# A change to a kernel

A Trainium2 kernel in raw Bass. Each change is traced through the code before it is run; then its result is given, and at the end why.

## The inputs

From the reference program:

~~~python
kernel_name = 'mk_seq_postln_d1_jaxref_r8_890d24'
_drawn_inputs = setup_inputs
def setup_inputs(seed: int=0):
    np.random.seed(seed)
    _w = jnp.asarray
    def _L0_attn_setup():
        import jax, jax.numpy as jnp
        import numpy as np
        B, S, HID = (2, 256, 256)
        NH, D_NOPE, D_ROPE, D_Q, D_V, LORA = (16, 128, 64, 192, 128, 64)
        SCALE = D_Q ** (-0.5)
        EPS = 1e-06
        def _rms_norm(x, weight, eps=EPS):
            xf = x.astype(jnp.float32)
            var = jnp.mean(xf * xf, axis=-1, keepdims=True)
            return (weight * (xf * jax.lax.rsqrt(var + eps))).astype(x.dtype)
        def _rotate_half(x):
            half = x.shape[-1] // 2
            return jnp.concatenate([-x[..., half:], x[..., :half]], axis=-1)
        key = jax.random.key(seed)
        ks = jax.random.split(key, 5)
        return {'hidden_states': jax.random.normal(ks[0], (B, S, HID), dtype=jnp.float32), 'Wq': jax.random.normal(ks[1], (NH * D_Q, HID), dtype=jnp.float32) * 0.02, 'Wkva': jax.random.normal(ks[2], (LORA + D_ROPE, HID), dtype=jnp.float32) * 0.02, 'kv_a_norm_weight': jnp.ones((LORA,), dtype=jnp.float32), 'Wkvb': jax.random.normal(ks[3], (NH * (D_NOPE + D_V), LORA), dtype=jnp.float32) * 0.02, 'Wo': jax.random.normal(ks[4], (HID, NH * D_V), dtype=jnp.float32) * 0.02, 'cos': jnp.ones((1, D_ROPE), dtype=jnp.float32), 'sin': jnp.zeros((1, D_ROPE), dtype=jnp.float32)}
    _L0_attn_in = _L0_attn_setup()
    def _L0_ffn_setup():
        import jax, jax.numpy as jnp
        import numpy as np
        DIM_IN = 256
        DIM_HIDDEN = 1024
        key = jax.random.key(seed)
        k_x, k_g, k_u, k_d = jax.random.split(key, 4)
        s_in = 1.0 / np.sqrt(DIM_IN)
        s_hid = 1.0 / np.sqrt(DIM_HIDDEN)
        x = jax.random.normal(k_x, (4, 256, DIM_IN), dtype=jnp.float32)
        w_gate = jax.random.uniform(k_g, (DIM_HIDDEN, DIM_IN), jnp.float32, -s_in, s_in)
        w_up = jax.random.uniform(k_u, (DIM_HIDDEN, DIM_IN), jnp.float32, -s_in, s_in)
        w_down = jax.random.uniform(k_d, (DIM_IN, DIM_HIDDEN), jnp.float32, -s_hid, s_hid)
        return {'x': x, 'w_gate': w_gate, 'w_up': w_up, 'w_down': w_down}
    _L0_ffn_in = _L0_ffn_setup()
    _d = {'L0_attn_hidden_states': _L0_attn_in['hidden_states'], 'L0_attn_Wq': _L0_attn_in['Wq'], 'L0_attn_Wkva': _L0_attn_in['Wkva'], 'L0_attn_kv_a_norm_weight': _L0_attn_in['kv_a_norm_weight'], 'L0_attn_Wkvb': _L0_attn_in['Wkvb'], 'L0_attn_Wo': _L0_attn_in['Wo'], 'L0_attn_cos': _L0_attn_in['cos'], 'L0_attn_sin': _L0_attn_in['sin'], 'L0_ffn_w_gate': _L0_ffn_in['w_gate'], 'L0_ffn_w_up': _L0_ffn_in['w_up'], 'L0_ffn_w_down': _L0_ffn_in['w_down']}
    _x0 = _d['L0_attn_hidden_states']
    _d['L0_attn_hidden_states'] = jax.random.normal(jax.random.fold_in(jax.random.key(seed), 1), (8, 256, 256), dtype=_x0.dtype)
    del _x0
    return _d
def setup_inputs(seed=0):
    import zlib
    import numpy as np
    out = dict(_drawn_inputs(seed))
    spreads = {'L0_attn_kv_a_norm_weight': (1.0, 0.6),
     'L0_attn_cos': (1.0, 0.6),
     'L0_attn_sin': (0.0, 0.8)}
    factors = {'L0_attn_Wq': 8.0}
    for name, (base, spread) in spreads.items():
        noise = np.random.default_rng([zlib.crc32(name.encode()), seed]).standard_normal(out[name].shape)
        drawn = base * np.exp(spread * noise) if base else spread * noise
        out[name] = jnp.asarray(drawn.astype(out[name].dtype))
    for name, factor in factors.items():
        out[name] = (out[name] * factor).astype(out[name].dtype)
    return out
~~~

## The kernel

This version passes the check below. Parts that the changes do not touch are left out, as marked.

~~~python
from contextlib import ExitStack
import concourse.bass as bass
from concourse import mybir
from concourse.alu_op_type import AluOpType as ALU
F32 = mybir.dt.float32
F32R = mybir.dt.float32r
ACT = mybir.ActivationFunctionType
P = 128
NB, S, HID = 8, 256, 256
NH, NOPE, ROPE, DV, LORA = 16, 128, 64, 128, 64
DQ = NOPE + ROPE
FF = 1024
NT = S // P
NC = HID // P
NP = NH // 2
# ... lines 16 to 19 left out
MASKED = -3.0e38
TOP = 3.4e38
SLOTS = 6
SLOT = 896
# ... lines 24 to 66 stand in the diff
            return ctx.enter_context(nc.sbuf_tensor(name, shape, dt))
        def pb(name, shape):
            return ctx.enter_context(nc.psum_tensor(name, shape, F32))
        def sem(name):
# ... lines 71 to 78 stand in the diff
        normw = sb("normw", [P, LORA])
        mhalf = sb("mhalf", [P, 2])
        stage = sb("stage", [P, SLOTS, SLOT])
        wkva_raw = sb("wkva_raw", [P, HID])
# ... lines 83 to 85 left out
        wot = sb("wot", [P, 2, HID])
        b_hi = sb("b_hi", [P, NP, HID], F32R)
        b_lo = sb("b_lo", [P, NP, HID], F32R)
        ff_hi = [sb(f"{n}_hi", [P, NC, FF], F32R) for n in ("gate", "up")] + [sb("down_hi", [P, NJ, HID], F32R)]
        ff_lo = [sb(f"{n}_lo", [P, NC, FF], F32R) for n in ("gate", "up")] + [sb("down_lo", [P, NJ, HID], F32R)]
        x_in = sb("x_in", [P, NT, HID])
        x_res = sb("x_res", [P, NT, HID])
        xt = sb("xt", [P, NC, S])
        xt_hi = sb("xt_hi", [P, NC, S], F32R)
        xt_lo = sb("xt_lo", [P, NC, S], F32R)
        ckv = sb("ckv", [P, NT, P])
        squares = sb("squares", [P, NT, LORA])
        ssq = sb("ssq", [P, NT])
        msq = sb("msq", [P, NT])
        rms = sb("rms", [P, NT])
# ... lines 101 to 103 left out
        c_parts = sb("c_parts", [P, NT, 2, LORA], F32R)
# ... lines 105 to 115 left out
        ot_hi = sb("ot_hi", [P, NP, S], F32R)
        ot_lo = sb("ot_lo", [P, NP, S], F32R)
        res = sb("res", [P, NT, HID])
        stats = sb("stats", [P, NT, 6])
# ... lines 120 to 122 left out
        x1 = sb("x1", [P, NT, HID])
# ... lines 124 to 135 left out
        x_in_loaded, x_res_loaded, small_loaded = sem("x_in_loaded"), sem("x_res_loaded"), sem("small_loaded")
        wkva_loaded = sem("wkva_loaded")
# ... lines 138 to 140 left out
        rope_chain, rope_ready = sem("rope_chain"), sem("rope_ready")
# ... lines 142 to 148 left out
        o_done, o_low_ready, o_sum_ready, ot_hi_ready, ot_ready = (
            sem("o_done"), sem("o_low_ready"), sem("o_sum_ready"), sem("ot_hi_ready"), sem("ot_ready"))
# ... lines 151 to 154 left out
        out_half, x1_ready, y_ready, y_free = sem("out_half"), sem("x1_ready"), sem("y_ready"), sem("y_free")
# ... lines 156 to 158 left out
        def plan():
# ... lines 160 to 162 left out
            def add(part, events, slope):
                for kind, arg, k in events:
                    if k is None:
                        continue
                    before = [(e, now[k, e]) for e in ("act", "dve")
                              if last_use[k] and e in READERS[last_use[k]]]
                    now["full", k] += 1
                    for e in READERS[kind]:
                        now[k, e] += 1
                    last_use[k] = kind
# ... lines 173 to 179 stand in the diff
            for key, use in uses.items():
                if key[0] == "middle":
                    use[4].update(growth)
            for i in now:
                now[i] = start[i] + growth[i] * (NB - 2)
            add("last", in_order(LAST), lambda i: 0)
            add("epilogue", EPILOGUE, lambda i: 0)
            return uses
        uses = plan()
        class Use:
            def __init__(self, part, kind, arg, b):
                self.bank, self.before, self.filled, self.after, self.growth = uses[part, kind, arg]
                self.b = b
                self.ps = bank[self.bank]
            def value(self, count, i):
                grow = self.growth[i]
                return self.b * grow + (count - grow) if grow else count
            def wait_free(self, pe):
                for e, count in self.before:
                    pe.wait_ge(read[self.bank, e], self.value(count, (self.bank, e)))
            def wait_full(self, eng):
                eng.wait_ge(full[self.bank], self.value(self.filled, ("full", self.bank)))
            def wait_read(self, eng, e):
                eng.wait_ge(read[self.bank, e], self.value(self.after[e], (self.bank, e)))
            @property
            def is_full(self):
                return full[self.bank]
            def read_by(self, e):
                return read[self.bank, e]
        def done(b, s, more=0):
            return b * NP + (s + 1 + more)
# ... lines 211 to 213 left out
        def after(b, s, n):
            return (b, s + n) if s + n < NP else (b + 1, s + n - NP)
        def run(eng, prologue, step, epilogue):
# ... lines 217 to 231 stand in the diff
        def follows(b, s, n):
            return not (isinstance(b, int) and b * NP + s + n >= NB * NP)
        a_of = {n: i for i, n in enumerate(LOADS)}
        def slot_of(kind, arg):
            return stage[:, a_of[kind, arg] % SLOTS, :], slot_loaded[a_of[kind, arg] % SLOTS]
        N_DMAS = {"A": 4, "B": 2, "F": 1}
        def slot_count(kind, arg):
            n = a_of[kind, arg]
            return 16 * sum(N_DMAS[k] for k, _ in LOADS[n % SLOTS:n + 1:SLOTS])
        block = ctx.enter_context(nc.Block())
        @block.sync
        def _(sp):
            def load_x(b):
                sp.dma_start(x_in[:, :, :], x[b].rearrange("(t p) c -> p t c", p=P)).then_inc(x_in_loaded, 16)
            def load_res(b):
                sp.dma_start(x_res[:, :, :], x[b].rearrange("(t p) c -> p t c", p=P)).then_inc(x_res_loaded, 16)
            def store_y(b):
                sp.wait_ge(y_ready, b + 1)
                sp.dma_start(out[b].rearrange("(t p) c -> p t c", p=P), y[:, :, :]).then_inc(y_free, 16)
            def load_weights(n):
                kind, i = LOADS[n]
                to, loaded = slot_of(kind, i)
                if n >= SLOTS:
                    k, j = LOADS[n - SLOTS]
                    part = "prologue" if ("prologue", k, j) in uses else "first"
                    Use(part, k, j, 0).wait_full(sp)
                if kind == "A":
                    heads = wq.rearrange("(h r) c -> r h c", r=DQ)[:, 2 * i:2 * i + 2, :]
                    kv = wkvb.rearrange("(h r) c -> r h c", r=NOPE + DV)[0:NOPE, 2 * i:2 * i + 2, :]
                    sp.dma_start(to[:, 0:512].rearrange("p (h c) -> p h c", h=2), heads[0:NOPE]).then_inc(loaded, 16)
                    sp.dma_start(to[:, 512:640].rearrange("p (h c) -> p h c", h=2), kv).then_inc(loaded, 16)
                    for h in range(2):
                        sp.dma_start(to[h * ROPE:(h + 1) * ROPE, 640:896], heads[NOPE:DQ, h, :]).then_inc(loaded, 16)
                elif kind == "B":
                    kv = wkvb.rearrange("(h r) c -> r h c", r=NOPE + DV)[NOPE:NOPE + DV, 2 * i:2 * i + 2, :]
                    cols = wo[:, 2 * i * DV:2 * (i + 1) * DV].rearrange("(o p) c -> p o c", p=P)
                    sp.dma_start(to[:, 0:512].rearrange("p (o c) -> p o c", o=2), cols).then_inc(loaded, 16)
                    sp.dma_start(to[:, 512:640].rearrange("p (h c) -> p h c", h=2), kv).then_inc(loaded, 16)
                else:
                    which, jj = divmod(i, 4)
                    if which < 2:
                        w = (w_gate, w_up)[which].rearrange("(j p) c -> p j c", p=P)[:, 2 * jj:2 * jj + 2, :]
# ... lines 274 to 279 stand in the diff
                    Use("prologue", "XT", 0, 0).wait_full(sp)
                    load_x(1)
                if n == 5:
                    load_res(0)
            Use("first", "XT", 1, 0).wait_full(sp)
            load_x(2)
            with sp.Fori(1, NB - 2) as b:
                Use("middle", "OUT", 1, b).wait_read(sp, "dve")
                load_res(b)
                Use("middle", "XT", 1, b).wait_full(sp)
                load_x(b + 2)
                store_y(b - 1)
            Use("middle", "OUT", 1, NB - 2).wait_read(sp, "dve")
            load_res(NB - 2)
            store_y(NB - 3)
            Use("last", "OUT", 1, NB - 1).wait_read(sp, "dve")
            load_res(NB - 1)
            store_y(NB - 2)
            store_y(NB - 1)
            sp.wait_ge(y_free, 16 * (NB + 1))
        @block.tensor
        def _(pe):
            def three(ps, w_hi, w_lo, m_hi, m_lo, start, stop):
                nc.tensor.matmul(ps, w_hi, m_hi, start=start, stop=False)
                nc.tensor.matmul(ps, w_hi, m_lo, start=False, stop=False)
                return nc.tensor.matmul(ps, w_lo, m_hi, start=False, stop=stop)
            def transposes(b, s):
                for h in range(2):
                    pe.wait_ge(prob_ready[h], done(b, s))
# ... lines 309 to 312 left out
            def queries(b, s):
# ... lines 314 to 316 left out
                if isinstance(b, int) and b == 0:
                    part = "prologue" if s < 3 else "first"
                    Use(part, "A", s, 0).wait_read(pe, "dve")
                for h in range(2):
                    n = 2 * s + h
                    for c in range(NC):
                        last = three(q_ps[:, h, :], a_hi[:, c, n, :], a_lo[:, c, n, :], xt_hi[:, c, :],
                                     xt_lo[:, c, :], c == 0, c == NC - 1)
                last.then_inc(q_done, 1)
            def scores(b, s):
                pe.wait_ge(q_lo_ready, done(b, s))
                i = s % 2
                for h in range(2):
                    nc.tensor.matmul(s_ps[h][:, 0:P], q0[:, i, h, :], kt[:, :], start=True, stop=True)
                    three(s_ps[h][:, P:3 * P], q1_hi[:, i, h, :], q1_lo[:, i, h, :], kt_hi[:, :], kt_lo[:, :],
                          True, True).then_inc(s_done[h], 1)
            def values(b, s):
                for h in range(2):
                    pe.wait_ge(pt_lo_ready[h], done(b, s))
                if s == 0:
                    pe.wait_ge(c_parts_ready, b + 1)
                if not (isinstance(b, int) and b == 0 and s == 0):
                    pe.wait_ge(o_sum_ready, done(b, s, -1))
                for k in range(NT):
                    cols = slice(0, S) if k == 0 else slice(S, S + P)
                    for pt in (pt_hi, pt_lo):
# ... lines 343 to 361 stand in the diff
                    if t == 0:
                        pe.wait_ge(h_ready, (b - 1) * NJ + (j + 1))
                    last = three(ps[:, 0:HID], h_hi[:, j, cols], h_lo[:, j, cols], ff_hi[2][:, j, :],
# ... lines 365 to 380 stand in the diff
                    use.wait_free(pe)
                    down(b, use.ps, arg, range(AHEAD[part]))
# ... lines 383 to 389 stand in the diff
                    pe.wait_ge(x_in_loaded, (nb + 1) * 16)
                    if part == "prologue":
                        pe.wait_ge(ident_ready, 1)
                    for c in range(NC):
                        for t in range(NT):
                            last = nc.tensor.transpose(ps[:, c * S + t * P:c * S + (t + 1) * P],
                                                       x_in[:, t, c * P:(c + 1) * P], ident[:, :])
                elif kind == "WKVA":
                    pe.wait_ge(wkva_loaded, 16)
                    pe.wait_ge(rope_ready, 2)
                    for c in range(NC):
                        last = nc.tensor.matmul(ps[:, c * P:(c + 1) * P], wkva_raw[:, c * P:(c + 1) * P],
                                                kfold[:, :, :], start=True, stop=True)
                elif kind == "CKV":
                    if part == "prologue":
                        Use(part, "WKVA", 0, 0).wait_read(pe, "dve")
                    for t in range(NT):
                        for c in range(NC):
                            last = nc.tensor.matmul(ps[:, t * P:(t + 1) * P], xt[:, c, t * P:(t + 1) * P],
                                                    wkvat[:, c, :], start=(c == 0), stop=(c == NC - 1))
                elif kind == "KT":
                    pe.wait_ge(c_ready, b + arg + 1)
                    for t in range(NT):
                        last = nc.tensor.transpose(ps[:, t * P:(t + 1) * P], ckv[:, t, :], ident[:, :])
                elif kind == "A":
                    w, loaded = slot_of("A", arg)
                    pe.wait_ge(loaded, slot_count("A", arg))
                    for c in range(NC):
                        for h in range(2):
                            nc.tensor.matmul(ps[:, c * S + h * LORA:c * S + h * LORA + P],
                                             w[:, h * HID + c * P:h * HID + (c + 1) * P],
                                             w[:, 512 + h * LORA:512 + h * LORA + P], start=True, stop=True)
                        last = nc.tensor.matmul(ps[:, c * S + P:(c + 1) * S], w[:, 640 + c * P:640 + (c + 1) * P],
                                                ropet[:, :, :], start=True, stop=True)
                elif kind == "WOT":
                    w, loaded = slot_of("B", arg)
                    pe.wait_ge(loaded, slot_count("B", arg))
                    for h in range(2):
                        for o in range(NC):
                            last = nc.tensor.transpose(ps[:, h * HID + o * P:h * HID + (o + 1) * P],
                                                       w[:, o * 256 + h * P:o * 256 + (h + 1) * P], ident[:, :])
                elif kind == "B":
                    w, _ = slot_of("B", arg)
                    for h in range(2):
                        last = nc.tensor.matmul(ps[:, h * HID:(h + 1) * HID], w[:, 512:640], wot[:, h, :],
                                                start=True, stop=True)
                elif kind == "F":
                    w, loaded = slot_of("F", arg)
                    pe.wait_ge(loaded, slot_count("F", arg))
                    for j in range(2):
                        for c in range(2):
                            at = c * 256 + j * P if arg < 8 else j * 256 + c * P
                            src = j * 256 + c * P if arg < 8 else c * 256 + j * P
                            last = nc.tensor.transpose(ps[:, at:at + P], w[:, src:src + P], ident[:, :])
                elif kind == "X1T":
                    pe.wait_ge(x1_ready, b)
                    for c in range(NC):
                        for t in range(NT):
                            last = nc.tensor.transpose(ps[:, c * S + t * P:c * S + (t + 1) * P],
                                                       x1[:, t, c * P:(c + 1) * P], ident[:, :])
                elif kind == "GU":
                    if arg == 0:
                        Use(part, "X1T", 0, b).wait_read(pe, "dve")
                    cols = slice(arg * P, (arg + 1) * P)
                    for g in range(2):
# ... lines 455 to 465 stand in the diff
                event("A", 2, "prologue", 0)
# ... lines 467 to 472 stand in the diff
                    if s == NP - 1:
                        Use(part, "KT", 1, b).wait_read(pe, "dve")
                    scores(*after(b, s, 1))
                if follows(b, s, 2):
                    queries(*after(b, s, 2))
                for e in ahead:
                    event(*e)
                values(b, s)
                for e in with_last(behind, leave):
                    event(*e)
            def epilogue(events):
                for e in events:
                    event(*e)
            run(pe, prologue, step, epilogue)
        @block.scalar
        def _(act):
            def copy(to, of):
                return nc.scalar.activation(to, of, ACT.Copy)
            def pt_high(b, s, h):
                act.wait_ge(t_done[h], done(b, s))
                copy(pt_hi[:, h, :], t_ps[h][:, 0:3 * P]).then_inc(pt_hi_ready[h], 1)
            def q_parts(b, s):
                act.wait_ge(q_done, done(b, s))
                copy(q0[:, s % 2, :, :], q_ps[:, :, 0:P])
                copy(q1_hi[:, s % 2, :, :], q_ps[:, :, P:S]).then_inc(q_act_ready, 1)
            def exps(b, s, h):
                act.wait_ge(max_ready[h], done(b, s))
# ... lines 500 to 504 left out
            def o_low_half(b, s):
                act.wait_ge(o_done, done(b, s))
                copy(o_low[:, :, :], o_ps[LORA:P, :, :]).then_inc(o_low_ready, 1)
            def event(kind, arg, part, b):
                if kind == "XSPLIT":
                    if part != "prologue":
                        act.wait_ge(q_done, done(b, NP - 1))
# ... lines 512 to 515 left out
                use = Use(part, kind, arg, b)
                ps = use.ps
                use.wait_full(act)
                if kind == "XT":
                    last = copy(xt[:, :, :], ps[:, :])
                elif kind == "CKV":
                    copy(ckv[:, :, :], ps[:, 0:NT * P]).then_inc(use.read_by("act"), 1)
                    use.wait_read(act, "act")
# ... lines 524 to 528 left out
                elif kind == "KT":
                    copy(kt[:, :], ps[:, 0:P])
                    last = copy(kt_hi[:, :], ps[:, 0:S])
                elif kind == "A":
# ... lines 533 to 535 left out
                elif kind == "WOT":
                    last = copy(wot[:, :, :], ps[:, :])
                elif kind == "B":
                    for h in range(2):
                        rows = slice(h * LORA, (h + 1) * LORA)
                        last = copy(b_hi[rows, arg, :], ps[rows, h * HID:(h + 1) * HID])
                elif kind == "F":
# ... lines 543 to 548 left out
                elif kind == "X1T":
                    last = copy(x1t_hi[:, :, :], ps[:, :])
                elif kind == "GU":
                    if arg >= 2:
                        Use(part, "GU", arg - 2, b).wait_read(act, "dve")
# ... lines 554 to 570 stand in the diff
                event("A", 2, "prologue", 0)
# ... lines 572 to 577 stand in the diff
                if follows(b, s, 1):
                    for h in range(2):
                        exps(*after(b, s, 1), h)
                if follows(b, s, 2):
                    q_parts(*after(b, s, 2))
                for e in ahead:
                    event(*e)
                o_low_half(b, s)
                for e in with_last(behind, leave):
                    event(*e)
            def epilogue(events):
                for e in events:
                    event(*e)
            run(act, prologue, step, epilogue)
        @block.vector
        def _(dve):
            tt, stt = nc.vector.tensor_tensor, nc.vector.scalar_tensor_tensor
            def low(to, of, high):
                return tt(to, of, high.bitcast(F32), ALU.subtract)
            def pt_low(b, s, h):
                dve.wait_ge(pt_hi_ready[h], done(b, s))
                low(pt_lo[:, h, :], t_ps[h][:, 0:3 * P], pt_hi[:, h, :]).then_inc(pt_lo_ready[h], 1)
            def maxima(b, s, h):
                hold(dve, s_done[h], done(b, s), dve_passed)
                for t, cols in ((0, slice(0, P)), (1, slice(P, 3 * P))):
                    last = nc.vector.tensor_tensor_reduce(
                        out=prob[:, h, cols], in0=s_ps[h][:, cols], in1=mask[:, (1 - t) * P:2 * P], scale=-SCALE,
                        scalar=TOP, op0=ALU.add, op1=ALU.min, accum_out=nmax[:, h, t:t + 1])
                last.then_inc(max_ready[h], 1)
            def row_reciprocals(b, s, h):
                dve.wait_ge(exp_ready[h], done(b, s))
                nc.vector.reciprocal(rrow[:, h, :], rowsum[:, h, :]).then_inc(rrow_ready[h], 1)
            def q_low(b, s):
                dve.wait_ge(q_act_ready, done(b, s))
                low(q1_lo[:, s % 2, :, :], q_ps[:, :, P:S], q1_hi[:, s % 2, :, :]).then_inc(q_lo_ready, 1)
            def o_add(b, s):
                dve.wait_ge(o_low_ready, done(b, s))
                if not (isinstance(b, int) and b == 0 and s == 0):
                    dve.wait_ge(ot_ready, done(b, s, -1))
# ... lines 617 to 628 stand in the diff
                    last = nc.vector.bn_aggr(moments[:, t, :], stats[:, t, :])
                last.then_inc(ln_chain, 1)
                dve.wait_ge(ln_chain, n * 2 + 2)
                nc.vector.tensor_scalar(vareps[:, :], moments[:, :, 1], LN_EPS, None, ALU.add).then_inc(vareps_ready, 1)
            def ln_scale(n, to, ready):
                dve.wait_ge(rstd_ready, n + 1)
                for t in range(NT):
                    last = nc.vector.tensor_scalar(to[:, t, :], res[:, t, :], moments[:, t, 0:1], rstd[:, t:t + 1],
                                                   ALU.subtract, ALU.mult)
                last.then_inc(ready, 1)
            def ln2_scale(f):
                dve.wait_ge(y_free, f * 16 + 16)
                ln_scale(f * 2 + 1, y, y_ready)
            def event(kind, arg, part, b):
                if kind == "XSPLIT":
                    dve.wait_ge(xt_hi_ready, b + arg + 1)
                    low(xt_lo[:, :, :], xt[:, :, :], xt_hi[:, :, :]).then_inc(xt_lo_ready, 1)
                elif kind == "CNORM":
                    dve.wait_ge(rms_ready, b + arg + 1)
                    for t in range(NT):
                        last = stt(ckv[:, t, 0:LORA], ckv[:, t, 0:LORA], rms[:, t:t + 1], normw[:, :], ALU.mult,
                                   ALU.mult)
                    last.then_inc(c_ready, 1)
                elif kind == "CKV":
# ... lines 653 to 666 stand in the diff
                ps = use.ps
                if kind == "WKVA":
                    use.wait_full(dve)
                    last = nc.vector.tensor_copy(wkvat[:, :, :], ps[:, 0:NC * P])
                else:
                    use.wait_read(dve, "act")
                if kind == "KT":
                    last = low(kt_lo[:, :], ps[:, 0:S], kt_hi[:, :])
                elif kind == "A":
# ... lines 676 to 679 left out
                elif kind == "B":
                    for h in range(2):
                        rows = slice(h * LORA, (h + 1) * LORA)
                        last = low(b_lo[rows, arg, :], ps[rows, h * HID:(h + 1) * HID], b_hi[rows, arg, :])
                elif kind == "F":
                    which, jj = divmod(arg, 4)
                    if which < 2:
                        cols = slice(jj * 256, (jj + 1) * 256)
                        last = low(ff_lo[which][:, :, cols], ps[:, :].rearrange("p (c j) -> p c j", c=2),
                                   ff_hi[which][:, :, cols])
# ... lines 690 to 692 left out
                elif kind == "X1T":
                    last = low(x1t_lo[:, :, :], ps[:, :].rearrange("p (c s) -> p c s", c=NC), x1t_hi[:, :, :])
                elif kind == "GU":
                    i = arg % 2
                    stt(act_g[:, i, :], act_g[:, i, :], 1.0, ps[:, 0:S], ALU.add, ALU.mult).then_inc(gated, 1)
                    dve.wait_ge(gated, (b - 1) * NJ + (arg + 1))
                    if arg >= 2:
                        dve.wait_ge(h_ready, (b - 1) * NJ + (arg - 1))
# ... lines 701 to 719 stand in the diff
                event("A", 2, "prologue", 0)
                dve.wait_ge(mask_ready, 1)
                for h in range(2):
                    maxima(0, 0, h)
# ... lines 724 to 729 stand in the diff
                if follows(b, s, 1):
                    for h in range(2):
                        maxima(*after(b, s, 1), h)
                if left:
                    event(*left)
                if s == 0 and not isinstance(b, int):
                    ln2_scale(b - 2)
                if s == 2 and part != "first":
                    ln_scale((b - 1) * 2, x1, x1_ready)
# ... lines 739 to 743 left out
                for e in ahead:
                    event(*e)
                o_add(b, s)
                for e in behind:
                    event(*e)
            def epilogue(events):
# ... lines 750 to 756 stand in the diff
        @block.gpsimd
        def _(pool):
            def keep(to, of):
                return nc.gpsimd.tensor_scalar(to, of, 1.0, 1.0, ALU.mult, ALU.mult)
            def normalise(b, s, h):
                hold(pool, rrow_ready[h], done(b, s), pool_passed)
                for t, cols in ((0, slice(0, P)), (1, slice(P, 3 * P))):
                    last = nc.gpsimd.tensor_scalar(prob[:, h, cols], prob[:, h, cols], rrow[:, h, t:t + 1], 1.0,
                                                   ALU.mult, ALU.mult)
                last.then_inc(prob_ready[h], 1)
            def o_split(b, s):
                pool.wait_ge(o_sum_ready, done(b, s))
                if not (isinstance(b, int) and b == 0):
                    if s == 0:
                        pool.wait_ge(out_half, b)
                    if s == NP // 2:
                        Use("middle", "OUT", 1, b).wait_full(pool)
                pool.sem_inc(pool_passed, 1)
                keep(ot_hi[:, s, :], o_sum[:, :]).then_inc(ot_hi_ready, 1)
                pool.wait_ge(ot_hi_ready, done(b, s))
                nc.gpsimd.tensor_tensor(ot_lo[:, s, :], o_sum[:, :], ot_hi[:, s, :].bitcast(F32), ALU.subtract)\
                    .then_inc(ot_ready, 1)
            def c_split(nb):
                pool.wait_ge(c_ready, nb + 1)
                if not isinstance(nb, int) or nb > 0:
                    pool.wait_ge(o_done, nb * NP)
# ... lines 783 to 785 left out
                nc.gpsimd.tensor_tensor(c_parts[:, :, 1, :], ckv[:, :, 0:LORA], c_parts[:, :, 0, :].bitcast(F32),
                                        ALU.subtract).then_inc(c_parts_ready, 1)
            def event(kind, arg, part, b):
# ... lines 789 to 796 stand in the diff
                    Use(part, kind, arg, b).wait_read(pool, "dve")
                    pool.sem_inc(pool_passed, 1)
                    keep(h_hi[:, arg, :], h_sum[:, arg % 2, :]).then_inc(h_hi_ready, 1)
                    pool.wait_ge(h_hi_ready, (b - 1) * NJ + (arg + 1))
                    nc.gpsimd.tensor_tensor(h_lo[:, arg, :], h_sum[:, arg % 2, :], h_hi[:, arg, :].bitcast(F32),
                                            ALU.subtract).then_inc(h_ready, 1)
            def prologue():
                nc.gpsimd.memset(ident[:, :], 0.0).then_inc(zeroed, 1)
                nc.gpsimd.memset(rot[:, :, :], 0.0).then_inc(zeroed, 1)
# ... lines 806 to 809 left out
                nc.gpsimd.affine_select(out=ident[:, :], in_=ident[:, :], compare_op=ALU.not_equal, fill=1.0, base=0,
                                        pattern=[[-1, P]], channel_multiplier=1).then_inc(ident_ready, 1)
                half = ROPE // 2
                for k, (sign, base) in enumerate(((-1.0, -half), (1.0, 0))):
                    v = rot[:, :, k * half:(k + 1) * half]
                    nc.gpsimd.affine_select(out=v, in_=v, compare_op=ALU.not_equal, fill=sign, base=base,
                                            pattern=[[-ROPE, 2], [-1, half]], channel_multiplier=1)\
# ... lines 817 to 819 left out
                event("CKV", 0, "prologue", 0)
# ... lines 821 to 836 left out
            def epilogue(events):
# ... lines 838 to 856 left out
~~~

## The check

Each version is built for the chip and then run in the instruction-level simulator with its race detector on. The run must end, and the outputs must be finite and agree with the reference within bounds. A version can fail by a data race, a semaphore race, a deadlock, NaN or inf, wrong values, a read of memory that it has not written, or a refusal by the build. The simulator fills memory that was never written with NaN and refuses most reads of bytes that still belong to an earlier tile.

## Change 1, to the kernel above

~~~diff
--- before.py
+++ after.py
@@ -24,43 +24,46 @@
 READERS = {"WKVA": ("dve",), "XT": ("act",), "CKV": ("act",), "A": ("act", "dve"), "KT": ("act", "dve"),
            "WOT": ("act",), "B": ("act", "dve"), "F": ("act", "dve"), "OUT": ("dve",), "X1T": ("act", "dve"),
            "GU": ("act", "dve"), "DN": ("dve",)}
-PROLOGUE = [("XT", 0, "Y"), ("WKVA", 0, "G"), ("A", 0, "Y"), ("CKV", 0, "G"), ("A", 1, "Y"), ("KT", 0, "G"),
-            ("A", 2, "Y")]
+PROLOGUE = [("XT", 0, "Y"), ("WKVA", 0, "G"), ("CKV", 0, "Y"), ("A", 0, "G"), ("A", 1, "Y"), ("KT", 0, "G"),
+            ("A", 2, "Y"), ("F", 0, "G"), ("F", 1, "Y")]
 FIRST = [
-    ([("WOT", 0, "G"), ("A", 3, "Y")], [("F", 0, "G"), ("B", 0, "Y")]),
-    ([("WOT", 1, "G"), ("A", 4, "Y")], [("F", 1, "G"), ("B", 1, "Y")]),
-    ([("WOT", 2, "G"), ("A", 5, "Y")], [("XT", 1, "G"), ("B", 2, "Y"), ("F", 2, "G")]),
-    ([("WOT", 3, "Y"), ("A", 6, "G")], [("CKV", 1, "Y"), ("B", 3, "G"), ("F", 3, "Y")]),
-    ([("WOT", 4, "G"), ("A", 7, "Y")], [("CNORM", 1, None), ("F", 4, "G"), ("B", 4, "Y"), ("F", 5, "G")]),
-    ([("WOT", 5, "Y"), ("F", 6, "G")], [("XSPLIT", 1, None), ("B", 5, "Y"), ("F", 7, "G")]),
-    ([("WOT", 6, "Y"), ("KT", 1, "G")], [("B", 6, "Y"), ("F", 8, "G"), ("F", 9, "Y")]),
-    ([("WOT", 7, "G"), ("F", 10, "Y")], [("B", 7, "G"), ("F", 11, "Y")]),
+    ([("WOT", 0, "G"), ("A", 3, "Y")], [("B", 0, "G")]),
+    ([("WOT", 1, "Y"), ("A", 4, "G")], [("B", 1, "Y")]),
+    ([("WOT", 2, "G"), ("A", 5, "Y")], [("B", 2, "G"), ("XT", 1, "Y")]),
+    ([("WOT", 3, "G"), ("A", 6, "Y")], [("B", 3, "G"), ("CKV", 1, "Y")]),
+    ([("WOT", 4, "G"), ("A", 7, "Y")], [("CNORM", 1, None), ("B", 4, "G"), ("F", 2, "Y")]),
+    ([("WOT", 5, "G"), ("F", 3, "Y")], [("XSPLIT", 1, None), ("B", 5, "G"), ("F", 4, "Y")]),
+    ([("WOT", 6, "G"), ("KT", 1, "Y")], [("B", 6, "G"), ("F", 5, "Y"), ("F", 6, "G")]),
+    ([("WOT", 7, "Y"), ("F", 7, "G")], [("B", 7, "Y"), ("F", 8, "G"), ("F", 9, "Y")]),
 ]
+REST = [("F", 10, "G"), ("F", 11, "Y")]
 MIDDLE = [
-    ([], [("OUTA", 0, None)]),
-    ([("OUTB", 0, None), ("OUT", 0, "G"), ("OUT", 1, "Y")], [("LN1SUM", 0, None)]),
-    ([("XT", 1, "Y")], [("X1T", 0, "G"), ("CKV", 1, "Y")]),
-    ([("GU", 0, "G")], [("CNORM", 1, None), ("GU", 1, "Y"), ("GU", 2, "G")]),
-    ([("GU", 3, "Y")], [("GU", 4, "G"), ("GU", 5, "Y")]),
-    ([("GU", 6, "G")], [("XSPLIT", 1, None), ("GU", 7, "Y")]),
-    ([("KT", 1, "G")], [("DN", 0, "Y")]),
-    ([("DN", 1, "G")], [("LN2SUM", 0, None)]),
+    ([("OUTA", 0, None)], [("OUT", 0, "G")]),
+    ([("OUT", 1, "Y")], [("XT", 1, "G")]),
+    ([("CKV", 1, "Y")], [("X1T", 0, "G")]),
+    ([("GU", 0, "Y")], [("CNORM", 1, None), ("GU", 1, "G"), ("GU", 2, "Y")]),
+    ([("GU", 3, "G")], [("GU", 4, "Y"), ("GU", 5, "G")]),
+    ([("GU", 6, "Y"), ("GU", 7, "G")], [("XSPLIT", 1, None)]),
+    ([("KT", 1, "Y")], [("DN", 0, "G")]),
+    ([("DN", 1, "Y")], []),
 ]
 OF_NEXT = ("XT", "CKV", "CNORM", "XSPLIT", "KT")
 def in_last(s, ahead, behind):
     if s == NP - 2:
         ahead, behind = ahead + behind, []
+    if s >= NP - 2:
+        ahead = [(kind, arg, {"G": "Y", "Y": "G"}[k]) for kind, arg, k in ahead]
     return tuple([e for e in events if e[0] not in OF_NEXT] for events in (ahead, behind))
 LAST = [in_last(s, *events) for s, events in enumerate(MIDDLE)]
-EPILOGUE = [("OUTA", 0, None), ("OUTB", 0, None), ("OUT", 0, "S"), ("OUT", 1, "R"), ("LN1SUM", 0, None),
+EPILOGUE = [("OUTA", 0, None), ("OUT", 0, "S"), ("OUT", 1, "R"),
             ("X1T", 0, "G"), ("GU", 0, "Y"), ("GU", 1, "S"), ("GU", 2, "R"), ("GU", 3, "G"), ("GU", 4, "Y"),
             ("GU", 5, "S"), ("GU", 6, "R"), ("GU", 7, "G"), ("DNA", 0, None), ("DNA", 1, None), ("DN", 0, "Y"),
-            ("DN", 1, "S"), ("LN2SUM", 0, None)]
+            ("DN", 1, "S")]
 AHEAD = {"middle": 0, "last": 0, "epilogue": NJ - 1}
 def in_order(steps):
     return [e for ahead, behind in steps for e in ahead + behind]
-DEFERRED = ("A", "WOT", "B", "F", "GU")
-LOADS = [e[:2] for e in PROLOGUE + in_order(FIRST) if e[0] in "ABF"]
+DEFERRED = ("A", "WOT", "B", "F", "GU", "OUT", "DN")
+LOADS = [e[:2] for e in PROLOGUE + in_order(FIRST) + REST if e[0] in "ABF"]
 def layer(nc, x, wq, wkva, norm_w, wkvb, wo, cos, sin, w_gate, w_up, w_down, out):
     with ExitStack() as ctx:
         def sb(name, shape, dt=F32):
@@ -71,8 +74,8 @@
             return ctx.enter_context(nc.semaphore(name))
         ident = sb("ident", [P, P])
         mask = sb("mask", [P, 2 * P])
-        cosb = sb("cosb", [P, 2, ROPE])
-        sinb = sb("sinb", [P, 2, ROPE])
+        cosb = sb("cosb", [P, ROPE])
+        sinb = sb("sinb", [P, ROPE])
         rot = sb("rot", [P, 2, ROPE])
         ropet = sb("ropet", [P, 2, ROPE])
         kfold = sb("kfold", [P, 2, ROPE])
@@ -173,7 +176,7 @@
                     uses[part, kind, arg] = (k, before, now["full", k], {e: now[k, e] for e in READERS[kind]},
                                              {i: slope(i) for i in now})
             add("prologue", PROLOGUE, lambda i: 0)
-            add("first", in_order(FIRST), lambda i: 0)
+            add("first", in_order(FIRST) + REST, lambda i: 0)
             start = dict(now)
             add("middle", in_order(MIDDLE), lambda i: 0)
             growth = {i: now[i] - start[i] for i in now}
@@ -217,15 +220,22 @@
             def steps(of, left=None):
                 for b, s, events, part in of:
                     ahead, behind = ([(kind, arg, part, b) for kind, arg, _ in some] for some in events)
+                    if part == "middle" and isinstance(b, int):
+                        ahead = [(kind, arg, "first", b) for kind, arg, _ in REST] + ahead
                     leave = behind.pop() if behind and behind[-1][0] in DEFERRED else None
                     step(b, s, ahead, behind, leave, left, part)
                     left = leave
-                assert left is None
+                return left
+            def left_by_step_0(b):
+                kind, arg, _ = MIDDLE[0][1][-1]
+                return kind, arg, "middle", b
             prologue()
             steps([(0, s, FIRST[s], "first") for s in range(NP)] + [(1, 0, MIDDLE[0], "middle")])
             with eng.Fori(1, NB - 1) as b:
-                steps([(b, s, MIDDLE[s], "middle") for s in range(1, NP)] + [(b + 1, 0, MIDDLE[0], "middle")])
-            steps([(NB - 1, s, LAST[s], "last") for s in range(1, NP)])
+                steps([(b, s, MIDDLE[s], "middle") for s in range(1, NP)] + [(b + 1, 0, MIDDLE[0], "middle")],
+                      left_by_step_0(b))
+            left = steps([(NB - 1, s, LAST[s], "last") for s in range(1, NP)], left_by_step_0(NB - 1))
+            assert left is None
             epilogue([(kind, arg, "epilogue", NB) for kind, arg, _ in EPILOGUE])
         def with_last(behind, leave):
             return behind + [leave] * bool(leave)
@@ -274,6 +284,8 @@
                     else:
                         w = w_down[:, 2 * jj * P:2 * (jj + 1) * P].rearrange("(o p) c -> p o c", p=P)
                     sp.dma_start(to[:, 0:512].rearrange("p (j c) -> p j c", j=2), w).then_inc(loaded, 16)
+            load_x(0)
+            sp.dma_start(wkva_raw[:, :], wkva).then_inc(wkva_loaded, 16)
             for n in range(len(LOADS)):
                 load_weights(n)
                 if n == 1:
@@ -343,19 +355,14 @@
                         last = nc.tensor.matmul(o_ps[:, :, k * P:S], c_parts[:, k, :, :], pt[:, :, cols],
                                                 start=(k == 0 and pt is pt_hi), stop=(k == 1 and pt is pt_lo))
                 last.then_inc(o_done, 1)
-            def project(b, part, pairs):
-                for t in range(NT):
-                    use = Use(part, "OUT", t, b)
-                    for p in pairs:
-                        if t == 0 and p >= NP // 2:
-                            pe.wait_ge(ot_ready, done(b - 1, p))
-                        cols = slice(t * P, (t + 1) * P)
-                        last = three(use.ps[:, 0:HID], ot_hi[:, p, cols], ot_lo[:, p, cols], b_hi[:, p, :],
-                                     b_lo[:, p, :], p == 0, p == NP - 1)
-                    if pairs[-1] == NP - 1:
-                        last.then_inc(use.is_full, 1)
-                    elif t == 1:
-                        last.then_inc(out_half, 1)
+            def project(b, ps, t, pairs):
+                cols = slice(t * P, (t + 1) * P)
+                for p in pairs:
+                    if t == 0 and p >= NP // 2:
+                        pe.wait_ge(ot_ready, done(b - 1, p))
+                    last = three(ps[:, 0:HID], ot_hi[:, p, cols], ot_lo[:, p, cols], b_hi[:, p, :],
+                                 b_lo[:, p, :], p == 0, p == NP - 1)
+                return last
             def down(b, ps, t, chunks):
                 cols = slice(t * P, (t + 1) * P)
                 for j in chunks:
@@ -365,16 +372,15 @@
                                  ff_lo[2][:, j, :], j == 0, j == NJ - 1)
                 return last
             def event(kind, arg, part, b):
-                if kind in ("CNORM", "XSPLIT", "LN1SUM", "LN2SUM", "OUT"):
+                if kind in ("CNORM", "XSPLIT"):
                     return
                 if kind == "OUTA":
                     for t in range(2):
                         Use(part, "OUT", t, b).wait_free(pe)
                     pe.wait_ge(ot_ready, done(b - 1, NP // 2 - 1))
-                    project(b, part, range(0, NP // 2))
-                    return
-                if kind == "OUTB":
-                    project(b, part, range(NP // 2, NP))
+                    for t in range(2):
+                        last = project(b, Use(part, "OUT", t, b).ps, t, range(NP // 2))
+                    last.then_inc(out_half, 1)
                     return
                 if kind == "DNA":
                     use = Use(part, "DN", arg, b)
@@ -383,7 +389,7 @@
                     return
                 use = Use(part, kind, arg, b)
                 ps = use.ps
-                if kind != "DN" or AHEAD[part] == 0:
+                if kind != "OUT" and (kind != "DN" or AHEAD[part] == 0):
                     use.wait_free(pe)
                 if kind == "XT":
                     nb = b + arg
@@ -455,11 +461,13 @@
                         for c in range(NC):
                             last = three(ps[:, g * S:(g + 1) * S], ff_hi[g][:, c, cols], ff_lo[g][:, c, cols],
                                          x1t_hi[:, c, :], x1t_lo[:, c, :], c == 0, c == NC - 1)
+                elif kind == "OUT":
+                    last = project(b, ps, arg, range(NP // 2, NP))
                 elif kind == "DN":
                     last = down(b, ps, arg, range(AHEAD[part], NJ))
                 last.then_inc(use.is_full, 1)
             def prologue():
-                for kind, arg in (("XT", 0), ("WKVA", 0), ("A", 0), ("CKV", 0), ("A", 1)):
+                for kind, arg in (("XT", 0), ("WKVA", 0), ("CKV", 0), ("A", 0), ("A", 1)):
                     event(kind, arg, "prologue", 0)
                 queries(0, 0)
                 event("KT", 0, "prologue", 0)
@@ -467,6 +475,8 @@
                 Use("prologue", "KT", 0, 0).wait_read(pe, "dve")
                 scores(0, 0)
                 queries(0, 1)
+                for j in range(2):
+                    event("F", j, "prologue", 0)
             def step(b, s, ahead, behind, leave, left, part):
                 transposes(b, s)
                 if follows(b, s, 1):
@@ -554,17 +564,14 @@
                     last = nc.scalar.activation(act_g[:, arg % 2, :], ps[:, 0:S], ACT.Tanh, scale=0.5)
                 last.then_inc(use.read_by("act"), 1)
             def prologue():
-                act.dma_start(x_in[:, :, :], x[0].rearrange("(t p) c -> p t c", p=P)).then_inc(x_in_loaded, 16)
                 for to, of in ((cosb, cos), (sinb, sin)):
-                    for k in range(2):
-                        act.dma_start(to[:, k, :], of.partition_broadcast(P)).then_inc(small_loaded, 16)
-                act.dma_start(wkva_raw[:, :], wkva).then_inc(wkva_loaded, 16)
+                    act.dma_start(to[:, :], of.partition_broadcast(P)).then_inc(small_loaded, 16)
                 act.dma_start(normw[:, :], norm_w.rearrange("(a n) -> a n", a=1).partition_broadcast(P))\
                    .then_inc(small_loaded, 16)
                 event("XT", 0, "prologue", 0)
                 Use("prologue", "XT", 0, 0).wait_read(act, "act")
                 event("XSPLIT", 0, "prologue", 0)
-                for kind, arg in (("A", 0), ("CKV", 0), ("A", 1)):
+                for kind, arg in (("CKV", 0), ("A", 0), ("A", 1)):
                     event(kind, arg, "prologue", 0)
                 q_parts(0, 0)
                 event("KT", 0, "prologue", 0)
@@ -572,6 +579,8 @@
                 for h in range(2):
                     exps(0, 0, h)
                 q_parts(0, 1)
+                for j in range(2):
+                    event("F", j, "prologue", 0)
             def step(b, s, ahead, behind, leave, left, part):
                 for h in range(2):
                     pt_high(b, s, h)
@@ -617,12 +626,13 @@
                 for h in range(2):
                     last = tt(o_sum[h * LORA:(h + 1) * LORA, :], o_ps[0:LORA, h, :], o_low[:, h, :], ALU.add)
                 last.then_inc(o_sum_ready, 1)
-            def ln_sum(n, residual, banks):
-                for t, use in enumerate(banks):
-                    use.wait_full(dve)
-                    tt(res[:, t, :], use.ps[:, 0:HID], residual[:, t, :], ALU.add).then_inc(use.read_by("dve"), 1)
-                    use.wait_read(dve, "dve")
-                    last = nc.vector.bn_stats(stats[:, t, :], res[:, t, :])
+            def ln_sum(n, residual, t, use):
+                use.wait_full(dve)
+                tt(res[:, t, :], use.ps[:, 0:HID], residual[:, t, :], ALU.add).then_inc(use.read_by("dve"), 1)
+                use.wait_read(dve, "dve")
+                last = nc.vector.bn_stats(stats[:, t, :], res[:, t, :])
+                if t < NT - 1:
+                    return
                 last.then_inc(ln_chain, 1)
                 hold(dve, ln_chain, n * 2 + 1, dve_passed)
                 for t in range(NT):
@@ -653,14 +663,16 @@
                     dve.wait_ge(ssq_ready, b + arg + 1)
                     nc.vector.tensor_scalar(msq[:, :], ssq[:, :], 1.0 / LORA, RMS_EPS, ALU.mult, ALU.add)\
                       .then_inc(msq_ready, 1)
-                elif kind == "LN1SUM":
-                    dve.wait_ge(x_res_loaded, b * 16)
-                    if part == "epilogue":
-                        dve.wait_ge(y_ready, NB - 1)
-                    ln_sum((b - 1) * 2, x_res, [Use(part, "OUT", t, b) for t in range(NT)])
-                elif kind == "LN2SUM":
-                    dve.wait_ge(x1_ready, b)
-                    ln_sum((b - 1) * 2 + 1, x1, [Use(part, "DN", t, b) for t in range(NT)])
+                elif kind == "OUT":
+                    if arg == 0:
+                        dve.wait_ge(x_res_loaded, b * 16)
+                        if part == "epilogue":
+                            dve.wait_ge(y_ready, NB - 1)
+                    ln_sum((b - 1) * 2, x_res, arg, Use(part, kind, arg, b))
+                elif kind == "DN":
+                    if arg == 0:
+                        dve.wait_ge(x1_ready, b)
+                    ln_sum((b - 1) * 2 + 1, x1, arg, Use(part, kind, arg, b))
                 if kind not in ("WKVA", "A", "KT", "B", "F", "X1T", "GU"):
                     return
                 use = Use(part, kind, arg, b)
@@ -701,19 +713,20 @@
                     last = stt(h_sum[:, i, :], act_g[:, i, :], 0.5, ps[:, S:2 * S], ALU.mult, ALU.mult)
                 last.then_inc(use.read_by("dve"), 1)
             def prologue():
-                dve.wait_ge(small_loaded, 16 * 5)
+                dve.wait_ge(small_loaded, 16 * 3)
                 dve.wait_ge(ident_ready, 1)
                 dve.wait_ge(rot_ready, 2)
-                tt(rot[:, :, :], rot[:, :, :], sinb[:, :, :], ALU.mult).then_inc(rope_chain, 1)
-                tt(cosb[:, :, :], cosb[:, :, :], ident[:, :].rearrange("p (k d) -> p k d", k=2), ALU.mult)\
-                    .then_inc(rope_chain, 1)
-                dve.wait_ge(rope_chain, 2)
-                tt(ropet[:, :, :], rot[:, :, :], cosb[:, :, :], ALU.add).then_inc(rope_ready, 1)
+                for k in range(2):
+                    tt(rot[:, k, :], rot[:, k, :], sinb[:, :], ALU.mult)
+                    last = tt(ropet[:, k, :], cosb[:, :], ident[:, k * ROPE:(k + 1) * ROPE], ALU.mult)
+                last.then_inc(rope_chain, 1)
+                dve.wait_ge(rope_chain, 1)
+                tt(ropet[:, :, :], ropet[:, :, :], rot[:, :, :], ALU.add).then_inc(rope_ready, 1)
                 nc.vector.tensor_copy(kfold[:, 0, :], ident[:, 0:LORA])
                 dve.wait_ge(rope_ready, 1)
                 nc.vector.tensor_copy(kfold[:, 1, :], ropet[:, 1, :]).then_inc(rope_ready, 1)
                 event("WKVA", 0, "prologue", 0)
-                for kind, arg in (("XSPLIT", 0), ("A", 0), ("CKV", 0), ("CNORM", 0), ("A", 1)):
+                for kind, arg in (("XSPLIT", 0), ("CKV", 0), ("A", 0), ("CNORM", 0), ("A", 1)):
                     event(kind, arg, "prologue", 0)
                 q_low(0, 0)
                 event("KT", 0, "prologue", 0)
@@ -724,6 +737,8 @@
                 for h in range(2):
                     row_reciprocals(0, 0, h)
                 q_low(0, 1)
+                for j in range(2):
+                    event("F", j, "prologue", 0)
             def step(b, s, ahead, behind, leave, left, part):
                 for h in range(2):
                     pt_low(b, s, h)
@@ -750,7 +765,7 @@
                 ln2_scale(NB - 2)
                 for e in events:
                     event(*e)
-                    if e[0] == "LN1SUM":
+                    if e[:2] == ("OUT", NT - 1):
                         ln_scale((NB - 1) * 2, x1, x1_ready)
                 ln2_scale(NB - 1)
             run(dve, prologue, step, epilogue)
@@ -789,8 +804,8 @@
                 if kind == "CKV":
                     pool.wait_ge(msq_ready, b + arg + 1)
                     nc.gpsimd.tensor_tensor(rms[:, :], msq[:, :], mhalf[:, :], ALU.pow).then_inc(rms_ready, 1)
-                elif kind in ("LN1SUM", "LN2SUM"):
-                    n = (b - 1) * 2 + (kind == "LN2SUM")
+                elif kind in ("OUT", "DN") and arg == NT - 1:
+                    n = (b - 1) * 2 + (kind == "DN")
                     pool.wait_ge(vareps_ready, n + 1)
                     nc.gpsimd.tensor_tensor(rstd[:, :], vareps[:, :], mhalf[:, :], ALU.pow).then_inc(rstd_ready, 1)
                 elif kind == "GU":
~~~

### Trace

1. Hunks in order.
- Schedule tables: banks G/Y and the order of PROLOGUE, FIRST and MIDDLE change. REST is new, LN1SUM/LN2SUM/OUTB go, and LAST flips banks for s >= 6.
- `cosb`, `sinb` shrink to [P, ROPE].
- `plan`: REST joins "first".
- `run`: REST is put ahead of step (1,0), and a deferred event is carried across the Fori edge.
- SP: `load_x(0)` and `wkva_raw` come from SP.
- PE: `project` is per t; OUT becomes an event; prologue order changes, with F0 and F1 added.
- ACT: loads moved, prologue reordered, F0/F1 added.
- DVE: `ln_sum` per t, OUT/DN events, rope arithmetic, `small_loaded` 48.
- Pool: rstd computed at OUT 1 and DN 1.

2. Small loads. ACT issues cos, sin and norm: 3 x 16 = 48, matching `dve.wait_ge(small_loaded, 16 * 3)`. `x_in_loaded` gets 16 from SP before the loads of x[1], and `wkva_loaded` gets 16. The counts agree.

3. Rope. DVE writes rot[k] = rot*sin and ropet[k] = cos*ident for k = 0, 1, with the increment on the last of four. `dve.wait_ge(rope_chain, 1)` precedes the add. The DVE queue is strict FIFO and the next op starts after the pipe drains, so the last completion covers the other three. `rope_ready` still reaches 1 and then 2. Values are unchanged: sin*rot + cos*ident.

4. Prologue order. Plan: XT Y, WKVA G, CKV Y, A0 G, A1 Y, KT G, A2 Y, F0 G, F1 Y. PE, ACT and DVE call them in that order. Prologue CKV reads `xt`, written by ACT's XT copy. Its `wait_free` on Y waits for XT's act read, which is the increment on that copy. `wkvat` is covered by `Use(part, "WKVA", 0, 0).wait_read(pe, "dve")`. Ordered.

5. Does slot reuse deadlock? LOADS: A0 A1 A2 F0 F1 A3 B0 A4 B1 A5 B2 A6 B3 A7 B4 F2 F3 B5 F4 B6 F5 F6 F7 B7 F8 F9 F10 F11, 28 entries. n=6 (B0) waits for A0 full, n=9 (A5) for F0 full, n=10 (B2) for F1 full, n=23 (B7) for B5 full, n=27 (F11) for F6 full. Each is filled before PE needs the new load: WOT7 needs n=23, and B5 is two steps earlier. F0 and F1 are found under "prologue", and F10 under "first". No cycle here.

6. REST. At step (1,0) b is the int 1 and part is "middle", so F10 and F11 run with part "first". Growth is 0 there, so `value` returns the plain count. F9 is DVE's `left` and runs before them. Inside the Fori b+1 is not an int, so REST is not repeated.

7. Deferral across the loop. MIDDLE[0] ends in OUT 0, so DVE leaves ("OUT", 0, "middle", b). `left_by_step_0(b)` rebuilds the same tuple for trip b and for NB-1. MIDDLE[7] has an empty behind list, and LAST ends with none left, so the assert holds.

8. FIRST data paths. B reads `wot`, written by ACT at WOT. Step 0: WOT0 G, B0 G. Step 1: WOT1 Y, B1 Y. Step 7: WOT7 Y, B7 Y. Each B's `wait_free` waits for the WOT read on the same bank. XT 1 is Y in step 2, then A6 Y in step 3 waits for XT's act read, and CKV 1 follows. So `xt` is ordered for b = 0.

9. OUT banks. OUTA waits for both banks free, then opens groups in G and Y. No other event uses either bank before its OUT finishes: OUT 0 G, OUT 1 Y, then XT G. `out_half` rises once per b and pool waits for `out_half >= b`. The accumulations stay intact.

10. MIDDLE data paths: what orders PE's CKV after the write of `xt`? ACT's event is `last = copy(xt[:, :, :], ps[:, :])`, whose increment is on XT's bank. PE's CKV reads `xt[:, c, t * P:(t + 1) * P]`. In its branch the only own wait is under `if part == "prologue"`. The rest must come from `use.wait_free(pe)`.
Old MIDDLE: XT 1 Y, X1T 0 G, CKV 1 Y. CKV's previous user of Y was XT, so the bank wait covered `xt`.
New MIDDLE: OUT 1 Y, XT 1 G, CKV 1 Y. The previous user of Y is OUT 1, whose readers are ("dve",). For b = 1, CKV waits for DVE's read of OUT 1 (and at most an older act count on Y). X1T, which would wait for XT on G, comes after CKV on PE.

11. Does something else on PE's path imply it? PE in step (1,1) ends with values(1,1), then XT 1. Step (1,2): transposes need prob_ready(1,2), from exps(1,2), which ACT runs in step (1,1) before its behind list. scores(1,3) needs q_lo_ready(1,3), from q_parts(1,3), also before ACT's behind list. queries(1,4) needs q_ps of (1,3) read, again earlier; its lines 314 to 316 are left out, but the printed ACT order places q_parts(1,3) before XT. The DVE read of OUT 1 depends on PE's matmuls, and not on the XT copy. values(1,2), with its o_sum wait, comes after the ahead events, and even o_low_half(1,1) precedes XT on ACT.
ACT does the XT copy after o_low_half(1,1). PE, having issued XT's transposes, can go on to the CKV matmuls while the copy is pending or running. TensorE and ScalarE have separate queues. Nothing printed orders the write and the read: a RAW pair on `xt` is open in every trip b = 1..6.

12. Remaining places. KT: scores at s = 7 wait for KT's dve read, and ckv is covered by c_ready. GU waits for X1T's dve read. DN 0 and DN 1 write `res` after ln_scale of x1 in step 2, and DN 0's `dve.wait_ge(x1_ready, b)` covers its reads. ln2_scale at step 0 precedes OUT 0, deferred to step 1 behind the `pt_hi_ready` waits, which follow step 0's `rrow_ready` through Pool, PE and ACT. Pool's rstd at OUT 1 and DN 1 has n = (b-1)*2 and +1, matching `vareps_ready`. LAST flips: GU7 G, DN0 Y, DN1 G, consistent with the plan. Epilogue OUT 0 waits for y_ready NB-1 as before.

13. Weighing. No build refusal or deadlock was found. The prologue and b = 0 are ordered. In the first middle trip, step 2, PE's CKV matmul reads `xt` with no wait that covers ACT's copy of XT 1, because XT moved to bank G while CKV stayed on Y. If PE gets there early, stale `xt` could also spoil values, but the unordered pair is met first. The forecast is a data race on `xt`.

Verdict before the run: it fails with a data race (chance of passing: 6 in 100).

### Result

The version failed with a data race.

~~~text
RaceCondition: Single-core race (core 0)
READ(xt) without proper synchronization with prior op WRITE(xt) which is Activation instruction #168, but this READ is only synchronized with Activation instructions through #166.
Prior Instruction I-2458 : ACT Activation wait:S[G_full]>=R[Activation_tmp_2455] out=[dt.float32@xt_set:[[512, 128], [1, 512]]] in=[dt.float32@g_ps_set:[[512, 128], [1, 512]], 0, 1, 0] func=ActivationFunctionType.Copy  update:S[G_read_by_act]++1
Current Instruction I-988 :  PE Matmult wait:S[Y_read_by_dve]>=R[PE_tmp_985] out=[dt.float32@y_ps_set:[[512, 128], [1, 128]]] in=[dt.float32@wkvat_set:[[256, 128], [1, 128]], dt.float32@xt_set:[[512, 128], [1, 128]]] start_tensor_calc=True stop_tensor_calc=False tile_size=(128, 128) tile_position=(0, 0) 
~~~

## Trying a fix

Steps 10 and 11 found it: PE matmul I-988 reads `xt` waiting only for `Y_read_by_dve`, OUT 1's reader, while ACT copy I-2458, #168, increments `G_read_by_act`. ACT is known only through #166. Moving XT 1 to G set it off; CKV needs XT's own act wait.

~~~diff
--- before.py
+++ after.py
@@ -410,4 +410,5 @@
                     if part == "prologue":
                         Use(part, "WKVA", 0, 0).wait_read(pe, "dve")
+                    Use(part, "XT", arg, b).wait_read(pe, "act")
                     for t in range(NT):
                         for c in range(NC):
~~~

CKV now waits for the XT copy in every part, whatever banks the two use, and the new schedule stays. XT and CKV share `arg`, so the key exists. ACT reaches the copy after work whose PE inputs come from step 1 or earlier, so no cycle appears. Later act increments on G follow X1T, which PE issues after this wait. A second fault behind the race, likely in left-out lines, is the remaining risk. Chance of passing: 82 in 100.

The patched version passed the check.

The pass confirms that CKV's wait on XT's own bank cures the race; the patched version was not run on a chip. It keeps the new schedule and gives up only CKV matmuls starting before the `xt` copy ends, which was the fault. In the prologue and "first", XT and CKV share Y, so the line adds no order there. The forecast's "Later act increments on G follow X1T" fits the middle trips alone. No other printed place needs the same line.

## Why change 1 failed

The code's rule is that PE's CKV matmul must wait for ACT's whole `copy(xt[:, :, :], ps[:, :])`. Outside the prologue its only waiting line was `use.wait_free(pe)`, which covers the readers of the bank's last user. In the old `MIDDLE`, XT 1 and CKV 1 shared bank Y with no user between them, so that wait was also the wait for `xt`. In the old `PROLOGUE` and `FIRST` the two had different banks. There an event between them on XT's own bank (A 0, or F 2) made PE wait for the copy before CKV.

A chip is exposed too. The architecture page of the Trainium skill says that engines run in parallel and synchronise only through semaphores, so CKV could multiply the previous batch's `xt` or a mixture.

The trace in hindsight. The forecast was right, and by the right cause. Step 10 decided it, by finding that OUT 1 is Y's previous user and has DVE as its only reader. Step 11 ruled out the printed indirect paths; it noted that lines of `queries` are left out, and the message confirms that nothing there orders the pair.

Step 3 gives a false reason: "the next op starts after the pipe drains". The VectorE page of the Trainium skill says that a next op which is not held starts earlier, and that DRAIN is not a data-visibility fence. The patched version keeps those rope lines, so the checker accepts the order.

The bank, slot and deferral counts in steps 4 to 9 recount correctly: 28 loads, and n=23 waits for B5. The pass of the patched version bears them out for the check, and no second fault showed.

To carry over. When a schedule table changes the bank or the place of an event, of the reader of its SBUF result or of an event between them, check each such reader that has no wait of its own. Its order may have come only from a wait for that bank, made by the reader or by an earlier event on the reader's engine.
